# A change to a kernel

A Trainium2 kernel in raw Bass for eight cores. Each change is traced through the code before it is run; then its result is given, and at the end why.

## The inputs

From the reference program:

~~~python
kernel_name = 'mk_sandwich_d1_jaxref_2048_db4f90'
def setup_inputs(seed: int = 0):
    np.random.seed(seed)
    _w = jnp.asarray
    def _L0_attn_setup():
        import jax, jax.numpy as jnp
        import numpy as np
        N_HEADS = 32
        N_KV_HEADS = 8
        ROPE_THETA = 10000.0
        def _rope(x):
            B, S, H, D = x.shape
            inv_freq = 1.0 / ROPE_THETA ** (jnp.arange(0, D, 2, dtype=jnp.float32) / D)
            ang = jnp.arange(S, dtype=jnp.float32)[:, None] * inv_freq[None, :]
            cos = jnp.cos(ang)[None, :, None, :].astype(x.dtype)
            sin = jnp.sin(ang)[None, :, None, :].astype(x.dtype)
            x1 = x[..., 0::2]
            x2 = x[..., 1::2]
            r1 = x1 * cos - x2 * sin
            r2 = x1 * sin + x2 * cos
            return jnp.stack([r1, r2], axis=-1).reshape(B, S, H, D)
        key = jax.random.key(seed)
        ks = jax.random.split(key, 5)
        dim, kv_dim = (2048, 512)
        B, S = (2, 1024)
        s = 0.02
        return {'x': jax.random.normal(ks[0], (B, S, dim), dtype=jnp.float32), 'wq': jax.random.normal(ks[1], (dim, dim), dtype=jnp.float32) * s, 'wk': jax.random.normal(ks[2], (dim, kv_dim), dtype=jnp.float32) * s, 'wv': jax.random.normal(ks[3], (dim, kv_dim), dtype=jnp.float32) * s, 'wo': jax.random.normal(ks[4], (dim, dim), dtype=jnp.float32) * s}
    _L0_attn_in = _L0_attn_setup()
    def _L0_ffn_setup():
        import jax, jax.numpy as jnp
        import numpy as np
        @jax.custom_vjp
        def ste_sign(x):
            return jnp.sign(x)
        def _ste_fwd(x):
            return (jnp.sign(x), None)
        def _ste_bwd(_, g):
            return (g,)
        ste_sign.defvjp(_ste_fwd, _ste_bwd)
        D_MODEL = 2048
        D_HIDDEN = 8192
        key = jax.random.key(seed)
        k_x, k_up, k_dn = jax.random.split(key, 3)
        x = jax.random.normal(k_x, (2, 2048, D_MODEL), dtype=jnp.float32)
        up_weight = jax.random.normal(k_up, (D_HIDDEN, D_MODEL), dtype=jnp.float32) * 0.02
        down_weight = jax.random.normal(k_dn, (D_MODEL, D_HIDDEN), dtype=jnp.float32) * 0.02
        up_scale = jnp.ones((D_HIDDEN,), dtype=jnp.float32)
        down_scale = jnp.ones((D_MODEL,), dtype=jnp.float32)
        output_scale = jnp.ones((1,), dtype=jnp.float32)
        return {'x': x, 'up_weight': up_weight, 'down_weight': down_weight, 'up_scale': up_scale, 'down_scale': down_scale, 'output_scale': output_scale}
    _L0_ffn_in = _L0_ffn_setup()
    _d = {
        "L0_attn_x": _L0_attn_in["x"],
        "L0_attn_wq": _L0_attn_in["wq"],
        "L0_attn_wk": _L0_attn_in["wk"],
        "L0_attn_wv": _L0_attn_in["wv"],
        "L0_attn_wo": _L0_attn_in["wo"],
        "L0_ffn_up_weight": _L0_ffn_in["up_weight"],
        "L0_ffn_down_weight": _L0_ffn_in["down_weight"],
        "L0_ffn_up_scale": _L0_ffn_in["up_scale"],
        "L0_ffn_down_scale": _L0_ffn_in["down_scale"],
        "L0_ffn_output_scale": _L0_ffn_in["output_scale"],
    }
    _x0 = _d["L0_attn_x"]
    _d["L0_attn_x"] = jax.random.normal(jax.random.fold_in(jax.random.key(seed), 1), (2, 4096, 2048), dtype=_x0.dtype)
    del _x0
    return _d
~~~

## The kernel

This version passes the check below. Parts that the changes do not touch are left out, as marked.

~~~python
import numpy as np
from contextlib import ExitStack
import concourse.bass as bass
import concourse.mybir as mybir
from concourse.bass_utils import run_bass_kernel_spmd
F32 = mybir.dt.float32
BF16 = mybir.dt.bfloat16
FP8 = mybir.dt.float8e4
AF = mybir.ActivationFunctionType
ALU = mybir.AluOpType
PAIRS = [(8 * pp + j, 8 * pp + 4 + j) for pp in range(4) for j in range(4)]
ORDER = (2, 3, 4, 5, 6, 7, 0, 1)
KEYS = [4 * g + i for g in (0, 2, 3, 4, 5, 6, 7, 1) for i in range(4)]
# ... lines 14 to 66 stand in the diff
    x = nc.dram_tensor("x", [4096, 2048], F32, kind="ExternalInput")
    wq = nc.dram_tensor("wq", [2048, 2048], F32, kind="ExternalInput")
    wk = nc.dram_tensor("wk", [512, 2048], F32, kind="ExternalInput")
    wv = nc.dram_tensor("wv", [256, 4096], F32, kind="ExternalInput")
    wo = nc.dram_tensor("wo", [512, 8192], F32, kind="ExternalInput")
    upw = nc.dram_tensor("upw", [4096, 4096], F32, kind="ExternalInput")
    dnw = nc.dram_tensor("dnw", [4096, 4096], F32, kind="ExternalInput")
    ups = nc.dram_tensor("ups", [128, 64], F32, kind="ExternalInput")
    dns = nc.dram_tensor("dns", [1, 2048], F32, kind="ExternalInput")
    outsc = nc.dram_tensor("outsc", [1, 1], F32, kind="ExternalInput")
    tabs = nc.dram_tensor("tabs", [1024, 1024], F32, kind="ExternalInput")
    ident = nc.dram_tensor("ident", [128, 128], F32, kind="ExternalInput")
    out = nc.dram_tensor("out", [1024, 2048], F32, kind="ExternalOutput")
    xr2sp = nc.dram_tensor("xr2sp", [1024, 2048], F32, kind="Internal")
    xnsp = nc.dram_tensor("xnsp", [1024, 8192], BF16, kind="Internal")
    scr_up = nc.dram_tensor("scr_up", [4096, 4096], FP8, kind="Internal")
    scr_dn = nc.dram_tensor("scr_dn", [4096, 4096], FP8, kind="Internal")
    g = ExitStack()
    BASE = 16512
    def at(name, kb, n, dt):
        return nc.alloc_sbuf_tensor_at(name, [128, n], dt, offset=BASE + int(kb * 1024))
    KT = at("KT", 0, 4 * 4096, BF16)
    VT = at("VT", 32, 4 * 4096, BF16)
    QA = at("QA", 64, 16 * 512, BF16)
    xnT0 = at("xnT0", 80, 16 * 512, BF16)
    R1 = at("R1", 96, 16 * 512, BF16)
# ... lines 93 to 99 stand in the diff
    ups_sb = at("ups_sb", 200.5, 64, F32)
# ... lines 101 to 108 stand in the diff
    junk = [at("junk0", 73, 2048, BF16), at("junk1", 172, 2048, BF16)]
# ... lines 110 to 136 stand in the diff
    def hid(hc):
        t, o = ((hidt[0], hc) if hc < 32 else (hidt[1], hc - 32) if hc < 40
                else (hidt[2], hc - 40) if hc < 48 else (hidt[3], hc - 48))
        return t[:, o * 512:(o + 1) * 512]
    def fbank(c):
        if c >= FIRST_UB:
# ... lines 143 to 156 stand in the diff
             "dnr", "c_dns", "dsc", "nv3", "ln3", "rs3", "o1", "o2",
             "xo0", "xo1", "xo2", "xo3", "so")
    S = {}
    for n in names:
        S[n] = g.enter_context(nc.semaphore(n))
    rope_no = {}
    for j, gr in enumerate(ORDER):
        for pp in range(2):
            rope_no["k", pp, gr] = len(rope_no) + 1
    for ch in CH:
        if ch[0] in "kq":
            rope_no[ch] = len(rope_no) + 1
    q_order = [ch for ch in CH if ch[0] == "q"]
    reload = []
    for gr, behind in ((7, ("v", 1, 1)), (2, ("v", 6, 1)), (3, ("v", 7, 1)), (4, ("v", 2, 1)),
                       (5, ("v", 3, 1)), (3, ("k", 3, 5)), (2, ("k", 3, 4)), (7, ("k", 3, 3)),
                       (6, ("k", 3, 2)), (1, ("k", 3, 7))):
# ... lines 174 to 176 left out
    for i, (gr, behind) in enumerate(reload):
# ... lines 178 to 182 left out
    for prior, ch in zip(users, users[1:]):
        if prior[2] != ch[2]:
            retab.append((ch[2], prior))
        tab_no[ch] = 4 + len(retab)
    for pi in range(16):
        tab_no["q", 1, pi] = 4 + len(retab)
    def sync_prog(e):
        e.dma_start(out=ups_sb[:], in_=ups[:]).then_inc(S["c_sm"], 16)
        e.dma_start(out=os_sb[:], in_=outsc.ap().to_broadcast([128, 1])).then_inc(S["c_sm"], 16)
        for i in range(32):
            gr, j = ORDER[i // 4], i // 4
            if i >= 4:
                e.wait_ge(S["nrm"], i - 3)
            e.dma_start(out=xb[i % 4][:], in_=x[gr * 512 + (i % 4) * 128:gr * 512 + (i % 4 + 1) * 128, :]
                        ).then_inc(S["xl%d" % (i % 4)], 16)
# ... lines 198 to 206 stand in the diff
                        e.wait_ge(S["spl1"], 16 * 4)
# ... lines 208 to 240 stand in the diff
                up_load(e, k)
        for k in range(32):
# ... lines 243 to 248 left out
        for k in range(8):
            e.dma_start(out=dnr[k][:], in_=scr_dn[(24 + k) * 128:(25 + k) * 128, :]
# ... lines 251 to 253 left out
    def table(e, j):
        if j >= 2:
            e.wait_ge(S["ro"], 2 * (j - 1))
        e.dma_start(out=tab[j % 2][:], in_=tabs[ORDER[j] * 128:(ORDER[j] + 1) * 128, :]
                    ).then_inc(S["tb%d" % (j % 2)], 16)
    def up_load(e, k):
        q = k % 32
        if k < 4:
            e.wait_ge(S["fdone"], NO["w", 3, 3] + 1)
        else:
            e.wait_ge(S["fdone"], NO["u", (k - 4) // 32, 2 * ((k - 4) % 32) + 1] + 1)
        if k < 32:
            e.wait_ge(S["f0s0"], 16 * (q + 1))
            e.wait_ge(S["f0s1"], 16 * (q + 1))
        e.dma_start(out=upb[k % 4][:], in_=scr_up[q * 128:(q + 1) * 128, :]
                    ).then_inc(S["up%d" % (k % 4)], 16)
# ... lines 270 to 276 stand in the diff
            r = k - 4
            if r % 8 == 7:
# ... lines 279 to 281 left out
        e.dma_start(out=dnb[k % 4][:], in_=scr_dn[q * 128:(q + 1) * 128, :]
                    ).then_inc(S["dn%d" % (k % 4)], 16)
    def gpsimd_prog(e):
        e.dma_start(out=id_bf[:], in_=ident[:]).then_inc(S["c_id"], 16)
# ... lines 286 to 290 left out
        for j, gr in enumerate(ORDER):
            if gr:
                e.wait_ge(S["tpE"], 8 * (j + 1))
                e.dma_start(out=xnsp[gr * 128:(gr + 1) * 128, :], in_=xnT(gr)[:]
                            ).then_inc(S["spl%d" % (gr % 2)], 16)
# ... lines 296 to 301 left out
            if j == 4:
                e.dma_start(out=wk_sb[3][:], in_=wk[384:512, :]).then_inc(S["w_k23"], 16)
# ... lines 304 to 340 stand in the diff
        pi = qi % 16
        e.dma_start(out=wq_sb[qi % 2][:], in_=wq[pi * 128:(pi + 1) * 128, :]
                    ).then_inc(S["wq%d" % (qi % 2)], 16)
    def f0_load(e, i):
        w = upw if i < 64 else dnw
        q, hf = (i % 64) // 2, i % 2
        if i >= 2:
            e.wait_ge(S["fb"], i - 1)
        e.dma_start(out=f0i[hf][:], in_=w[q * 128:(q + 1) * 128, hf * 2048:(hf + 1) * 2048]
                    ).then_inc(S["f0l%d" % hf], 16)
    def tensor_prog(e):
        def transposes(i):
            e.wait_ge(S["nrm"], i + 1)
            for h in range(2):
                if i >= 1:
                    e.wait_ge(S["tpE"], 2 * (i - 1) + h + 1)
                dst = bank(h).bitcast(BF16)
# ... lines 358 to 361 left out
        def v_tile(i):
            gr = ORDER[i // 4]
# ... lines 364 to 373 left out
        def k_group(j, pp):
            gr = ORDER[j]
# ... lines 376 to 381 left out
            for dc in range(16):
                m = e.matmul(bank(2 + i % 2), wk_sb[pp][:, dc * 128:(dc + 1) * 128],
                             xnT(gr)[:, dc * 512:(dc + 1) * 512], start=(dc == 0), stop=(dc == 15))
            m.then_inc(S["kmm"], 1)
        def fill(c, k):
            kind, a, b = CH[c]
            dst = bank(fbank(c))
            if k == 0:
                if FIRST_TB <= c < FIRST_TB + 4:
# ... lines 391 to 398 stand in the diff
                    if (a - 1, b) in have:
                        e.wait_ge(S["r%d" % (b % 2)], 16 * have[a - 1, b])
                m = e.matmul(dst, wk_sb[a][:, k * 128:(k + 1) * 128], xnT(b)[:, k * 512:(k + 1) * 512],
                             start=(k == 0), stop=(k == 15))
                end = k == 15
            elif kind == "v":
                if k == 0:
                    e.wait_ge(S["w_v23"], 16)
                half, tl = k // 8, 2 * b + k // 8
                for dc in range(2 * (k % 8), 2 * (k % 8) + 2):
                    m = e.matmul(dst[:, half * 256:(half + 1) * 256],
                                 xnT(a)[:, dc * 512 + tl * 128:dc * 512 + (tl + 1) * 128],
                                 wv_sb[1][:, dc * 256:(dc + 1) * 256],
                                 start=(dc == 0), stop=(dc == 15))
                end = k == 15
            elif kind == "q":
                qi = 16 * a + b
                if k == 0:
                    e.wait_ge(S["wq%d" % (qi % 2)], 16 * (qi // 2 + 1))
                    if a == 1 and b == 0:
                        e.wait_ge(S["r1"], 16 * have[2, 1])
                src = R1 if a else xnT0
                m = e.matmul(dst, wq_sb[qi % 2][:, k * 128:(k + 1) * 128], src[:, k * 512:(k + 1) * 512],
                             start=(k == 0), stop=(k == 15))
# ... lines 423 to 447 stand in the diff
                             xn2T[:, k * 512:(k + 1) * 512], start=(k == 0), stop=(k == 15))
                end = k == 15
            if end:
                m.then_inc(S["fdone"], 1)
        def score(m):
            u, s = m // 32, m % 32
            kc, pi = KEYS[s], u % 16
            pp, qt = pi // 4, (QB if u >= 16 else QA)
            if s == 0:
# ... lines 457 to 463 stand in the diff
                             KT[r:r + 64, pp * 4096 + kc * 128:pp * 4096 + (kc + 1) * 128],
                             qt[r:r + 64, pi * 512:(pi + 1) * 512], start=True, stop=True)
            t.then_inc(S["sc"], 1)
# ... lines 467 to 492 stand in the diff
            transposes(i)
# ... lines 494 to 499 left out
        for k in range(16):
            fill(0, k)
        v_tile(31)
        k_group(7, 0)
# ... lines 504 to 521 stand in the diff
        for half in range(2):
            for dq in range(4):
                bk = 4 * ((dq + half) % 2)
                if half == 1 and dq == 3:
                    e.wait_ge(S["dnr"], 16 * 8)
                    for tl in range(4):
                        e.wait_ge(S["dev"], 16 + 4 + tl + 1)
                        for hc in range(64):
                            m = e.matmul(bank(bk + tl), hid(hc)[:, tl * 128:(tl + 1) * 128],
                                         dnr[hc // 8][:, (hc % 8) * 512:(hc % 8 + 1) * 512],
                                         start=(hc == 0), stop=(hc == 63))
                        m.then_inc(S["dd"], 1)
                    continue
                if half == 0 and dq == 0:
# ... lines 536 to 542 stand in the diff
                    L = 32 * half + 8 * dq + k
                    e.wait_ge(S["dn%d" % (L % 4)], 16 * (L // 4 + 1))
                    for hh in range(8):
                        hc = 8 * k + hh
                        for tl in range(4):
                            if hc == 0 and (dq >= 2 or (half == 1 and dq == 0)):
                                e.wait_ge(S["dev"], 16 * half + 4 * (dq - 2) + tl + 1)
                            m = e.matmul(bank(bk + tl), hid(hc)[:, tl * 128:(tl + 1) * 128],
                                         dnb[L % 4][:, hh * 512:(hh + 1) * 512],
                                         start=(hc == 0), stop=(hc == 63))
                            if hc == 63:
# ... lines 554 to 561 stand in the diff
                        fill(c, k)
    def scalar_prog(e):
        def rstd(dst, tmp, var, scale, ln, rs, k):
            e.activation(tmp, var, AF.Ln, bias=epsb[:], scale=scale).then_inc(ln, 1)
            e.wait_ge(ln, k + 1)
            e.activation(dst, tmp, AF.Exp, scale=-0.5).then_inc(rs, 1)
# ... lines 568 to 600 left out
        e.wait_ge(S["kmm"], 16)
# ... lines 602 to 615 stand in the diff
                if i == 0:
                    e.wait_ge(S["xn2"], 4)
                else:
                    e.wait_ge(S["xr2"], 4 + i)
                e.dma_start(out=xa[2][:], in_=x[(4 + i) * 128:(5 + i) * 128, :]).then_inc(S["xaB"], 16)
                rstd_1(4 + i)
# ... lines 622 to 626 left out
        e.wait_ge(S["fev"], FIRST_UB)
        e.wait_ge(S["xst"], 16 * 8)
        for tl in range(2):
            xo_load(e, tl)
        for tl in range(4):
# ... lines 632 to 635 left out
        for tl in range(4, 6):
            xo_load(e, tl)
        e.wait_ge(S["fdone"], NCH)
        for tl in range(6, 8):
            xo_load(e, tl)
        for tl in range(4, 8):
            rstd_3(tl)
            out_store(e, tl)
    def xo_load(e, tl):
        if tl >= 2 and tl < 6:
            e.wait_ge(S["o2"], tl - 1)
        e.dma_start(out=xo[tl][:], in_=xr2sp[tl * 128:(tl + 1) * 128, :]
                    ).then_inc(S["xo%d" % (tl if tl < 2 else tl % 2 if tl < 6 else tl - 4)], 16)
# ... lines 649 to 651 left out
    def vector_prog(e):
        rc = [0]
# ... lines 654 to 660 stand in the diff
            e.tensor_tensor(t[:, 512:1024], t[:, 512:1024], tab[tb][:, 512:1024],
                            ALU.mult).then_inc(S["rp"], 1)
            e.wait_ge(S["rp"], k + 1)
            e.tensor_tensor(dst, t[:, 0:512], t[:, 512:1024], ALU.add).then_inc(S["ro"], 1)
# ... lines 665 to 676 left out
        def evac_t(i):
            j, gr, tl = i // 4, ORDER[i // 4], i % 4
# ... lines 679 to 693 left out
        def rope_k(i):
            j, pp = i // 2, i % 2
            gr = ORDER[j]
# ... lines 697 to 701 left out
        def evac(c):
            kind, a, b = CH[c]
            src = bank(fbank(c))
            e.wait_ge(S["fdone"], c + 1)
# ... lines 706 to 710 left out
            elif kind == "q":
                if a:
                    e.wait_ge(S["tb1"], 16 * tab_no["q", 1, b])
                rope(src, a, (QB if a else QA)[:, b * 512:(b + 1) * 512], S["fev"], c + 1)
            elif kind == "v":
                kc = 4 * a + 2 * b
                for p in range(2):
                    t = e.tensor_copy(
                        VT[:, (2 + p) * 4096 + kc * 128:(2 + p) * 4096 + (kc + 2) * 128
                           ].rearrange("p (t c) -> p t c", c=128),
                        src.rearrange("p (t a c) -> p t a c", a=2, c=128)[:, :, p, :])
                t.then_inc(S["fev"], 1)
            elif kind == "w":
                s, tl = a % 4, 4 * (a // 4) + b
                o = (b * 4 + s) * 6
# ... lines 726 to 743 stand in the diff
            e.wait_ge(S["swp"], u + 1)
# ... lines 745 to 755 stand in the diff
            e.wait_ge(S["f0l%d" % hf], 16 * (i // 2 + 1))
            e.tensor_scalar(f0i[hf][:], f0i[hf][:], -TINY, TINY, ALU.max, ALU.min).then_inc(S["fa"], 1)
            e.wait_ge(S["fa"], i + 1)
            if i >= 2:
                e.wait_ge(S["f0s%d" % hf], 16 * (i // 2))
            e.tensor_scalar(f0o[hf][:], f0i[hf][:], HUGE, None, ALU.mult, saturate=False
                            ).then_inc(S["fb"], 1)
        def mean_1(tl):
            o, b = (tl % 4) * 4, (tl % 4) * 24
            e.wait_ge(S["fev"], NO["w", 4 * (tl // 4) + 3, tl % 4] + 1)
            e.bn_aggr(agg[:, o:o + 2], bns[:, b:b + 24]).then_inc(S["nvA"], 1)
# ... lines 767 to 771 left out
        def stats_2(tl, h):
            e.wait_ge(S["xr2"], tl + 1)
            for s in range(2 * h, 2 * h + 2):
                o = 96 + ((tl % 4) * 4 + s) * 6
                t = e.bn_stats(bns[:, o:o + 6], y1[tl][:, s * 512:(s + 1) * 512])
            t.then_inc(S["bn2"], 1)
            if h == 1:
                o, b = 16 + (tl % 4) * 4, 96 + (tl % 4) * 24
                e.wait_ge(S["bn2"], 2 * tl + 2)
                e.bn_aggr(agg[:, o:o + 2], bns[:, b:b + 24]).then_inc(S["nv2"], 1)
        def norm_2(tl):
            o = 16 + (tl % 4) * 4
# ... lines 784 to 791 stand in the diff
                            ALU.subtract, ALU.mult).then_inc(S["xn2"], 1)
        def evac_d(i):
            half, dq, tl = i // 16, (i % 16) // 4, i % 4
            bk = 4 * ((dq + half) % 2) + tl
            y = yd[4 * half + tl][:, dq * 512:(dq + 1) * 512]
            o = 192 + (tl * 4 + dq) * 6
            e.wait_ge(S["dd"], i + 1)
            e.tensor_tensor(y, bank(bk), dnsb[:, dq * 512:(dq + 1) * 512], ALU.mult).then_inc(S["dev"], 1)
            e.wait_ge(S["dev"], i + 1)
            e.bn_stats(bns[:, o:o + 6], y).then_inc(S["bnA"], 1)
        def mean_3(tl):
            o, b = 32 + (tl % 4) * 4, 192 + (tl % 4) * 24
            e.wait_ge(S["bnA"], 16 * (tl // 4) + 12 + tl % 4 + 1)
            e.bn_aggr(agg[:, o:o + 2], bns[:, b:b + 24]).then_inc(S["nv3"], 1)
# ... lines 806 to 810 left out
        def add_3(tl):
            slot, cnt = (tl, 1) if tl < 2 else (tl % 2, tl // 2 + 1) if tl < 6 else (tl - 4, 1)
            e.wait_ge(S["o1"], tl + 1)
            e.wait_ge(S["xo%d" % slot], 16 * cnt)
            e.tensor_tensor(yd[tl][:], yd[tl][:], xo[tl][:], ALU.add).then_inc(S["o2"], 1)
        e.memset(epsb[:], 1e-5).then_inc(S["memset"], 1)
        e.memset(ones[:], 1.0).then_inc(S["memset"], 1)
# ... lines 818 to 831 left out
        evac(0)
# ... lines 833 to 869 stand in the diff
                mean_1(4 + i)
            if 1 <= i <= 4:
                tl = 3 + i
                centre(tl)
                e.wait_ge(S["xaB"], 16 * i)
                e.wait_ge(S["z"], tl + 1)
                e.tensor_tensor(y1[tl][:], y1[tl][:], xa[2][:], ALU.add).then_inc(S["xr2"], 1)
                stats_2(tl, 0)
                stats_2(tl, 1)
# ... lines 879 to 902 left out
        for tl in range(4):
# ... lines 904 to 929 left out
def make_in_maps(L0_attn_x, L0_attn_wq, L0_attn_wk, L0_attn_wv, L0_attn_wo,
# ... lines 931 to 936 left out
    wo = np.asarray(L0_attn_wo)[cols, :].reshape(16, 128, 4, 512).transpose(2, 1, 0, 3)
# ... lines 938 to 955 left out
        in_maps.append(dict(shared, x=np.ascontiguousarray(xr), tabs=_tables(qc)))
# ... lines 957 to 966 left out
~~~

## The check

Each version is built for the chip and then run in the instruction-level simulator with its race detector on. The run must end, and the outputs must be finite and agree with the reference within bounds. A version can fail by a data race, a semaphore race, a deadlock, NaN or inf, wrong values, a read of memory that it has not written, or a refusal by the build. The simulator fills memory that was never written with NaN and refuses most reads of bytes that still belong to an earlier tile.

## Change 1, to the kernel above

~~~diff
--- before.py
+++ after.py
@@ -14,53 +14,56 @@
 PASS1 = (1, 0, 6, 7, 2, 3, 4, 5)
 PASS2 = (0, 5, 4, 3, 2, 7, 6, 1)
 STEPS = 1024
-RING = 6
+WINDOWS = 128
+RING = 11
 TINY = 2.0 ** -126
 HUGE = 2.0 ** 126
 SWAP = [i ^ 1 for i in range(32)]
 def plan():
     chains = [("q", 0, 0)]
+    room = [[] for _ in range(WINDOWS)]
+    when = {}
+    def put(ch, w):
+        room[w].append(len(chains))
+        when[ch] = w
+        chains.append(ch)
+    w = 0
     for j, gr in enumerate(PASS1):
-        chains += [("q", 0, j + 1), ("k", 2, gr), ("v", gr, 0), ("v", gr, 1)]
+        for ch in (("q", 0, j + 1), ("k", 2, gr), ("v", gr, 0), ("v", gr, 1)):
+            put(ch, w)
+            w += 1
     for j, gr in enumerate(PASS2):
-        chains.append(("k", 3, gr))
+        put(("k", 3, gr), w)
+        w += 1
         if j < 7:
-            chains.append(("q", 0, 9 + j))
-    chains += [("q", 1, pi) for pi in range(16)]
-    chains += [("w", s, tl) for s in range(4) for tl in range(4)]
-    chains += [("t", tl, b) for tl in range(4) for b in range(4)]
-    chains += [("u", 0, hc) for hc in range(64)]
-    work = [[] for _ in range(STEPS)]
-    done = [[] for _ in range(STEPS)]
-    when = {chains[0]: -1}
-    c, k = 1, 0
-    for n in range(STEPS):
-        room = 0 if n % 2 or (n >= 256 and n % 32 == 0) else 4
-        while room and c < len(chains):
-            kind, a, b = chains[c]
-            if k == 0:
-                if kind == "w" and n < 526:
-                    break
-                if kind == "t" and n < when["w", 3, a] + 17:
-                    break
-                if kind == "u" and b == 0 and n < when["t", 3, 3] + 4:
-                    break
-            work[n].append((c, k))
-            k += 1
-            room -= 1
-            if k == (1 if kind == "t" else 16):
-                done[n].append(c)
-                when[chains[c]] = n
-                c, k = c + 1, 0
-    rest = c if k == 0 else c + 1
-    tail = [] if k == 0 else [(c, i) for i in range(k, 16)]
+            put(("q", 0, 9 + j), w)
+            w += 1
+    for pi in range(16):
+        put(("q", 1, pi), w + (1 if pi == 15 else 0))
+        w += 1
+    w = 66
+    for s in range(4):
+        for tl in range(4):
+            put(("w", s, tl), w)
+            w += 1
+    for tl in range(4):
+        for b in range(2):
+            put(("t", tl, b), when["w", 3, tl] + 4)
+    w = when["t", 3, 1] + 1
+    for hc in range(64):
+        if w < WINDOWS:
+            put(("u", 0, hc), w)
+        else:
+            chains.append(("u", 0, hc))
+        w += 1
+    rest = 1 + sum(len(r) for r in room)
     chains += [("w", 4 + s, tl) for s in range(4) for tl in range(4)]
-    chains += [("t", 4 + tl, b) for tl in range(4) for b in range(4)]
+    chains += [("t", 4 + tl, b) for tl in range(4) for b in range(2)]
     chains += [("u", 1, hc) for hc in range(64)]
-    return chains, work, done, when, tail, rest
+    return chains, room, when, rest
 def build_nc():
     nc = bass.Bass("TRN2", target_bir_lowering=False)
-    CH, WORK, DONE, WHEN, TAIL, REST = plan()
+    CH, ROOM, WHEN, REST = plan()
     NO = {ch: c for c, ch in enumerate(CH)}
     NCH = len(CH)
     FIRST_TB, FIRST_UB = NO["t", 4, 0], NO["u", 1, 0]
@@ -93,7 +96,7 @@
     R0 = at("R0", 112, 16 * 512, BF16)
     QB = at("QB", 112, 16 * 512, BF16)
     tab = [at("tab0", 176, 1024, F32), at("tab1", 180, 1024, F32)]
-    rt = [at("rt0", 184, 1024, F32), at("rt1", 188, 1024, F32)]
+    rt = at("rt", 184, 1024, F32)
     wq_sb = [at("wq0", 192, 2048, BF16), at("wq1", 196, 2048, BF16)]
     id_bf = at("id_bf", 200, 128, BF16)
     ones = at("ones", 200.25, 128, BF16)
@@ -101,8 +104,8 @@
     epsb = at("epsb", 200.75, 1, F32)
     os_sb = at("os_sb", 200.8125, 1, F32)
     st = at("st", 201, 64, F32)
-    bns = at("bns", 201.5, 3 * 4 * 4 * 6, F32)
-    agg = at("agg", 203, 64, F32)
+    bns = at("bns", 201.25, 3 * 4 * 4 * 6, F32)
+    agg = at("agg", 202.5, 64, F32)
     xb = [at("xb0", 16, 2048, F32), at("xb1", 24, 2048, F32),
           at("xb2", 48, 2048, F32), at("xb3", 56, 2048, F32)]
     xn = [at("xn0", 65, 2048, BF16), at("xn1", 69, 2048, BF16)]
@@ -110,27 +113,27 @@
     wk_sb = [at("wk0", 128, 2048, BF16), at("wk1", 132, 2048, BF16),
              at("wk2", 144, 2048, BF16), at("wk3", 148, 2048, BF16)]
     wv_sb = [at("wv01", 136, 4096, BF16), at("wv23", 152, 4096, BF16)]
-    ex = at("ex", 128, RING * 1024, BF16)
+    ex = [at("ex%d" % i, o, 1024, BF16)
+          for i, o in enumerate((128, 130, 132, 134, 136, 138, 174, 188, 190, 203.25, 205.25))]
     pvs = at("pvs", 140, 512, F32)
     sms = at("sms", 142, 512, F32)
     f0i = [at("f0i0", 160, 2048, BF16), at("f0i1", 164, 2048, BF16)]
     f0o = [at("f0o0", 168, 2048, FP8), at("f0o1", 170, 2048, FP8)]
     swp = at("swp", 172, 512, F32)
-    rcp = at("rcp", 174, 512, F32)
-    pan = [at("pan0", 144, 8192, BF16), at("pan1", 184, 8192, BF16),
-           at("pan2", 8, 8192, BF16), at("pan3", 40, 8192, BF16)]
+    pan = [[at("pan%d%d" % (i, h), o, 4096, BF16) for h, o in enumerate(two)]
+           for i, two in enumerate(((144, 152), (176, 192), (8, 16), (40, 48)))]
     y1 = [at("y1_%d" % i, o, 2048, F32) for i, o in enumerate((80, 88, 96, 104, 128, 136, 160, 168))]
-    xa = [at("xa0", 176, 2048, F32), at("xa1", 32, 2048, F32), at("xaB", 176, 2048, F32)]
-    xn2 = [at("xn2_%d" % i, o, 2048, BF16) for i, o in enumerate((0, 4, 0, 4, 16, 20, 128, 132))]
+    xa = [at("xa0", 0, 2048, F32), at("xa1", 32, 2048, F32), at("xaB", 184, 2048, F32)]
+    xn2 = [at("xn2_%d" % i, o, 2048, BF16) for i, o in enumerate((184, 184, 184, 184, 16, 20, 128, 132))]
     xn2T = at("xn2T", 144, 16 * 512, BF16)
-    upb = [at("upb%d" % i, 184 + 4 * i, 4096, FP8) for i in range(4)]
+    upb = [at("upb%d" % i, o, 4096, FP8) for i, o in enumerate((176, 180, 192, 196))]
     hidt = [at("hid_a", 80, 32 * 512, BF16), at("hid_b", 0, 8 * 512, BF16),
             at("hid_c", 32, 8 * 512, BF16), at("hid_d", 64, 16 * 512, BF16)]
     dnb = [at("dnb%d" % i, o, 4096, FP8) for i, o in enumerate((24, 28, 56, 60))]
     dnsb = at("dnsb", 8, 2048, F32)
     yd = [at("yd%d" % i, o, 2048, F32) for i, o in enumerate((40, 48, 112, 120, 128, 136, 160, 168))]
     dnr = [at("dnr%d" % i, o, 4096, FP8) for i, o in enumerate((40, 44, 48, 52, 112, 116, 120, 124))]
-    xo = [at("xo%d" % i, o, 2048, F32) for i, o in enumerate((176, 16, 176, 16, 176, 16, 184, 192))]
+    xo = [at("xo%d" % i, o, 2048, F32) for i, o in enumerate((184, 16, 184, 16, 184, 16, 176, 192))]
     P = g.enter_context(nc.psum_tensor("P", [128, 4096], F32))
     def bank(b):
         return P[:, b * 512:(b + 1) * 512]
@@ -143,14 +146,16 @@
             return (c - FIRST_UB) % 4
         if c >= FIRST_TB:
             return (c - FIRST_TB) % 4
-        return 6 + c % 2
+        if c >= REST:
+            return 4 + c % 2
+        return 7
     def xnT(gr):
         return xnT0 if gr == 0 else (R1 if gr % 2 else R0)
     names = ("c_id", "c_sm", "memset", "w_v01", "w_k01", "w_k23", "w_v23",
              "xl0", "xl1", "xl2", "xl3", "mn", "sq", "nv", "ln", "rs", "nrm", "tpT", "tpE",
              "kmm", "kfr", "vmm", "vv", "spl0", "spl1", "tb0", "tb1", "rp", "ro",
              "wq0", "wq1", "r0", "r1", "sc", "ex", "pv", "sm", "pvev", "smev", "swp", "sum",
-             "rcp", "ao", "fdone", "fev", "fa", "fb", "f0l0", "f0l1", "f0s0", "f0s1",
+             "iv", "ao", "fdone", "fev", "fa", "fb", "f0l0", "f0l1", "f0s0", "f0s1",
              "wo0", "wo1", "bnA", "nvA", "lnA", "rsA", "z", "xa0", "xa1", "xaB", "xr2", "xst",
              "bn2", "nv2", "ln2", "rs2", "xn2",
              "up0", "up1", "up2", "up3", "dn0", "dn1", "dn2", "dn3", "dnf", "dd", "dev",
@@ -198,9 +203,14 @@
             if i % 4 == 1 and i >= 5:
                 table(e, j - 1)
         table(e, 7)
-        for n in range(STEPS):
+        for w in range(WINDOWS):
+            scr = scr_up if w < 64 else scr_dn
+            q, hf = (w % 64) // 2, w % 2
+            e.wait_ge(S["fb"], w + 1)
+            e.dma_start(out=scr[q * 128:(q + 1) * 128, hf * 2048:(hf + 1) * 2048],
+                        in_=f0o[hf][:]).then_inc(S["f0s%d" % hf], 16)
             for k, (gr, behind) in enumerate(reload):
-                if WHEN[behind] == n:
+                if WHEN[behind] == w:
                     e.wait_ge(S["fdone"], NO[behind] + 1)
                     if k == 0:
                         e.wait_ge(S["spl0"], 16 * 3)
@@ -208,33 +218,24 @@
                     e.dma_start(out=xnT(gr)[:], in_=xnsp[gr * 128:(gr + 1) * 128, :]
                                 ).then_inc(S["r%d" % (gr % 2)], 16)
             for gr, prior in retab:
-                if WHEN[prior] + 1 == n:
+                if WHEN[prior] == w:
                     e.wait_ge(S["ro"], rope_no[prior])
                     e.dma_start(out=tab[1][:], in_=tabs[gr * 128:(gr + 1) * 128, :]
                                 ).then_inc(S["tb1"], 16)
-            if n % 8 == 6:
-                i = n // 8
-                scr = scr_up if i < 64 else scr_dn
-                q, hf = (i % 64) // 2, i % 2
-                e.wait_ge(S["fb"], i + 1)
-                e.dma_start(out=scr[q * 128:(q + 1) * 128, hf * 2048:(hf + 1) * 2048],
-                            in_=f0o[hf][:]).then_inc(S["f0s%d" % hf], 16)
             for tl in range(4):
-                if n == WHEN["w", 3, tl] - 12 + 14 * (tl % 2):
-                    if tl == 0:
-                        e.wait_ge(S["ro"], rope_no["q", 1, 15])
-                    elif tl == 1:
-                        e.wait_ge(S["sm"], 16 * 20)
+                if w == max(80, WHEN["w", 3, tl] + 1):
+                    if tl < 2:
+                        e.wait_ge(S["sm"], 4 * 20)
                     else:
                         e.wait_ge(S["xr2"], tl - 1)
                     e.dma_start(out=xa[tl % 2][:], in_=x[tl * 128:(tl + 1) * 128, :]
                                 ).then_inc(S["xa%d" % (tl % 2)], 16)
-                if n == WHEN["w", 3, tl] + 9:
+                if w == WHEN["w", 3, tl] + 3:
                     e.wait_ge(S["xr2"], tl + 1)
                     e.dma_start(out=xr2sp[tl * 128:(tl + 1) * 128, :], in_=y1[tl][:]
                                 ).then_inc(S["xst"], 16)
             for k in range(32):
-                if n == (WHEN["w", 3, 3] + 2 + k if k < 4 else WHEN.get(("u", 0, 2 * (k - 4) + 1), -1)):
+                if w == (WHEN["w", 3, 3] + 2 if k < 4 else WHEN.get(("u", 0, 2 * (k - 4) + 1), -1)):
                     up_load(e, k)
         for k in range(32):
             if k >= 4 and ("u", 0, 2 * (k - 4) + 1) not in WHEN:
@@ -270,7 +271,7 @@
     def dn_load(e, k):
         q = k % 32
         if k == 0:
-            e.wait_ge(S["sm"], 16 * 32)
+            e.wait_ge(S["sm"], 4 * 32)
             e.wait_ge(S["f0s0"], 16 * 64)
             e.wait_ge(S["f0s1"], 16 * 64)
         if k >= 4:
@@ -304,37 +305,39 @@
         f0_load(e, 0)
         f0_load(e, 1)
         wq_load(e, 2)
-        for n in range(STEPS):
+        for w in range(WINDOWS):
+            if w + 2 < WINDOWS:
+                f0_load(e, w + 2)
             for qi in range(3, 32):
-                if WHEN[q_order[qi - 2]] == n:
+                if WHEN.get(q_order[qi - 2], -1) == w:
                     wq_load(e, qi)
-            if n % 8 == 6 and n // 8 + 2 < 128:
-                f0_load(e, n // 8 + 2)
-            if n == WHEN["k", 3, 1] + 1:
+            if w == WHEN["k", 3, 1] + 1:
                 e.wait_ge(S["fdone"], NO["k", 3, 1] + 1)
-                e.dma_start(out=pan[0][:], in_=wo[0:128, :]).then_inc(S["wo0"], 16)
-            if n == WHEN["q", 1, 15] + 2:
+                wo_load(e, 0, 0)
+            if w == WHEN["q", 1, 15]:
                 e.wait_ge(S["ro"], rope_no["q", 1, 15])
-                e.dma_start(out=pan[1][:], in_=wo[128:256, :]).then_inc(S["wo1"], 16)
+                wo_load(e, 1, 1)
             for s in range(2):
-                if n == WHEN["w", s, 3] + 1:
+                if w == WHEN["w", s, 3]:
                     e.wait_ge(S["fdone"], NO["w", s, 3] + 1)
-                    e.dma_start(out=pan[s][:], in_=wo[(2 + s) * 128:(3 + s) * 128, :]
-                                ).then_inc(S["wo%d" % s], 16)
+                    wo_load(e, s, 2 + s)
             for tl in range(4):
-                if n == WHEN["w", 3, tl] + 5:
+                if w == WHEN["w", 3, tl] + 2:
                     e.wait_ge(S["z"], tl + 1)
                     e.wait_ge(S["xa%d" % (tl % 2)], 16 * (tl // 2 + 1))
                     e.tensor_tensor(y1[tl][:], y1[tl][:], xa[tl % 2][:], ALU.add).then_inc(S["xr2"], 1)
-        e.wait_ge(S["sm"], 16 * 32)
-        e.dma_start(out=pan[2][:], in_=wo[0:128, :]).then_inc(S["wo0"], 16)
-        e.dma_start(out=pan[3][:], in_=wo[128:256, :]).then_inc(S["wo1"], 16)
+        e.wait_ge(S["sm"], 4 * 32)
+        wo_load(e, 2, 0)
+        wo_load(e, 3, 1)
         for s in range(2):
             e.wait_ge(S["fdone"], NO["w", 4 + s, 3] + 1)
-            e.dma_start(out=pan[2 + s][:], in_=wo[(2 + s) * 128:(3 + s) * 128, :]
-                        ).then_inc(S["wo%d" % s], 16)
+            wo_load(e, 2 + s, 2 + s)
         e.wait_ge(S["fdone"], NO["w", 6, 3] + 1)
         e.dma_start(out=dnsb[:], in_=dns.ap().to_broadcast([128, 2048])).then_inc(S["c_dns"], 16)
+    def wo_load(e, slot, s):
+        for h in range(2):
+            e.dma_start(out=pan[slot][h][:], in_=wo[s * 128:(s + 1) * 128, h * 4096:(h + 1) * 4096]
+                        ).then_inc(S["wo%d" % (slot % 2)], 16)
     def wq_load(e, qi):
         if qi >= 2:
             e.wait_ge(S["fdone"], NO[q_order[qi - 2]] + 1)
@@ -391,8 +394,10 @@
                     e.wait_ge(S["dev"], 9 + c - FIRST_TB)
                 elif FIRST_TB + 4 <= c:
                     e.wait_ge(S["fev"], c - 3)
-                elif c >= 2:
+                elif c >= REST:
                     e.wait_ge(S["fev"], c - 1)
+                elif c >= 1:
+                    e.wait_ge(S["fev"], c)
             if kind == "k":
                 if k == 0:
                     e.wait_ge(S["w_k23"], 32)
@@ -423,25 +428,25 @@
                 end = k == 15
             elif kind == "w":
                 if k == 0:
-                    e.wait_ge(S["wo%d" % (a % 2)], 16 * (a // 2 + 1))
+                    e.wait_ge(S["wo%d" % (a % 2)], 32 * (a // 2 + 1))
                     if b == 0 and a % 4 == 0:
                         e.wait_ge(S["ao"], 16 * (a // 4 + 1))
                 src, pn = (QB, pan[2 + a % 2]) if a >= 4 else (QA, pan[a % 2])
                 m = e.matmul(dst, src[:, k * 512 + b * 128:k * 512 + (b + 1) * 128],
-                             pn[:, k * 512:(k + 1) * 512], start=(k == 0), stop=(k == 15))
+                             pn[k // 8][:, (k % 8) * 512:(k % 8 + 1) * 512], start=(k == 0), stop=(k == 15))
                 end = k == 15
             elif kind == "t":
                 e.wait_ge(S["xn2"], a + 1)
-                for j in range(4):
-                    dc = 4 * b + j
-                    m = e.matmul(dst[:, j * 128:(j + 1) * 128], xn2[a][:, dc * 128:(dc + 1) * 128],
-                                 id_bf[:], start=True, stop=True)
+                for j in range(8):
+                    dc = 8 * b + j
+                    m = e.transpose(dst.bitcast(BF16)[:, j * 128:(j + 1) * 128],
+                                    xn2[a][:, dc * 128:(dc + 1) * 128], id_bf[:])
                 end = True
             else:
                 L = 32 * a + b // 2
                 if k == 0:
                     if b == 0:
-                        e.wait_ge(S["fev"], NO["t", 4 * a + 3, 3] + 1)
+                        e.wait_ge(S["fev"], NO["t", 4 * a + 3, 1] + 1)
                     if b % 2 == 0:
                         e.wait_ge(S["up%d" % (L % 4)], 16 * (L // 4 + 1))
                 m = e.matmul(dst, upb[L % 4][:, (b % 2) * 2048 + k * 128:(b % 2) * 2048 + (k + 1) * 128],
@@ -457,7 +462,7 @@
                 e.wait_ge(S["ro"], rope_no["q", u // 16, pi])
             if s % 4 == 0 and pi % 4 == 0 and u < 16:
                 e.wait_ge(S["ro"], rope_no["k", pp, kc // 4])
-            b = (m % 2) * 1024
+            b = (m % 3) * 1024
             for h in range(2):
                 r = 64 * h
                 t = e.matmul(P[:, b + h * 512:b + (h + 1) * 512],
@@ -467,26 +472,36 @@
         def values(n):
             u, s = n // 32, n % 32
             pp = (u % 16) // 4
-            if s == 1 and u >= 1:
+            if s == 0 and u >= 1:
                 e.wait_ge(S["pvev"], u)
-            if s % 4 == 1 and u == 8:
+            if u == 8:
                 e.wait_ge(S["fev"], NO["v", KEYS[s] // 4, 1] + 1)
-            for m in (n - 1, n):
+            for m in range(n, n + 4):
                 kc = KEYS[m % 32]
                 for h in range(2):
-                    t = e.matmul(P[64 * h:64 * h + 64, 2048:2560],
+                    t = e.matmul(P[64 * h:64 * h + 64, 3072:3584],
                                  VT[:, pp * 4096 + kc * 128 + 64 * h:pp * 4096 + kc * 128 + 64 * h + 64],
-                                 ex[:, (m % RING) * 1024 + h * 512:(m % RING) * 1024 + (h + 1) * 512],
+                                 ex[m % RING][:, h * 512:(h + 1) * 512],
                                  start=(m % 32 == 0), stop=(m % 32 == 31))
             t.then_inc(S["pv"], 1)
-            if s == 1 and u >= 1:
-                e.wait_ge(S["smev"], u)
-            for i in range(4):
-                m, h = n - 1 + i % 2, i // 2
-                t = e.matmul(P[32 * i:32 * i + 32, 2560:3072], ones[:, 32 * i:32 * i + 32],
-                             ex[:, (m % RING) * 1024 + h * 512:(m % RING) * 1024 + (h + 1) * 512],
-                             start=(s == 1), stop=(s == 31))
+        def sums(w):
+            e.wait_ge(S["fev"], 1 + sum(len(ROOM[v]) for v in range(w + 1)))
+            for m in range(8 * w, 8 * w + 8, 2):
+                for i in range(4):
+                    t = e.matmul(P[32 * i:32 * i + 32, 3584:4096], ones[:, 32 * i:32 * i + 32],
+                                 ex[(m + i % 2) % RING][:, (i // 2) * 512:(i // 2 + 1) * 512],
+                                 start=(m % 8 == 0), stop=(m % 8 == 6))
             t.then_inc(S["sm"], 1)
+        def behind(w, half):
+            for c in ROOM[w]:
+                if half == 0 and c == ROOM[w][0] and w >= 1:
+                    e.wait_ge(S["smev"], w)
+                if CH[c][0] == "t":
+                    if CH[c][2] == half:
+                        fill(c, 0)
+                else:
+                    for k in range(8 * half, 8 * half + 8):
+                        fill(c, k)
         e.wait_ge(S["c_id"], 16)
         e.wait_ge(S["memset"], 2)
         for i in range(32):
@@ -504,18 +519,23 @@
         k_group(7, 1)
         e.wait_ge(S["kfr"], 16)
         e.wait_ge(S["vv"], 32)
-        score(0)
-        score(1)
-        for n in range(STEPS):
-            e.wait_ge(S["ex"], n + 1)
-            if n + 2 < STEPS:
-                score(n + 2)
-            if n % 2 == 1:
-                values(n)
-            for c, k in WORK[n]:
-                fill(c, k)
-        for c, k in TAIL:
-            fill(c, k)
+        for m in range(3):
+            score(m)
+        for p in range(STEPS // 2):
+            w, j = p // 4, p % 4
+            for m in (2 * p + 3, 2 * p + 4):
+                if m < STEPS:
+                    e.wait_ge(S["ex"], m - 2)
+                    score(m)
+            if j % 2 == 0:
+                behind(w, j // 2)
+            else:
+                e.wait_ge(S["ex"], 2 * p + 2)
+                values(2 * p - 2)
+            if j == 3:
+                if not ROOM[w]:
+                    e.wait_ge(S["smev"], w)
+                sums(w)
         for c in range(REST, FIRST_TB):
             for k in range(16):
                 fill(c, k)
@@ -536,7 +556,7 @@
                     e.wait_ge(S["fev"], FIRST_TB)
                 if half == 0 and dq == 1:
                     e.wait_ge(S["pvev"], 32)
-                    e.wait_ge(S["smev"], 32)
+                    e.wait_ge(S["smev"], WINDOWS)
                 if half == 1 and dq <= 1:
                     e.wait_ge(S["fev"], NCH)
                 for k in range(8):
@@ -554,8 +574,8 @@
                                 m.then_inc(S["dd"], 1)
                         if k < 7 and hh == 7:
                             m.then_inc(S["dnf"], 1)
-                        if half == 0 and dq == 3 and hc % 4 == 3:
-                            fill(FIRST_TB + hc // 4, 0)
+                        if half == 0 and dq == 3 and hc % 8 == 7:
+                            fill(FIRST_TB + hc // 8, 0)
             if half == 0:
                 for c in range(FIRST_UB, NCH):
                     for k in range(16):
@@ -602,14 +622,13 @@
         for n in range(STEPS):
             e.wait_ge(S["sc"], n + 1)
             if n >= RING:
-                e.wait_ge(S["sm"], (n - RING) // 2 + 1)
-            e.activation(ex[:, (n % RING) * 1024:(n % RING + 1) * 1024],
-                         P[:, (n % 2) * 1024:(n % 2 + 1) * 1024], AF.Exp,
+                e.wait_ge(S["sm"], (n - RING) // 8 + 1)
+            e.activation(ex[n % RING][:], P[:, (n % 3) * 1024:(n % 3 + 1) * 1024], AF.Exp,
                          bias=-20.0, scale=0.125).then_inc(S["ex"], 1)
             for tl in range(4):
-                if n == WHEN["w", 3, tl] + 3:
+                if n == 8 * (WHEN["w", 3, tl] + 1) + 3:
                     rstd_1(tl)
-                if n == WHEN["w", 3, tl] + 13:
+                if n == 8 * (WHEN["w", 3, tl] + 3) + 3:
                     rstd_2(tl)
         for i in range(5):
             if i < 4:
@@ -654,7 +673,9 @@
         def rope(src, tb, dst, free, free_count):
             k = rc[0]
             rc[0] += 1
-            t = rt[k % 2]
+            t = rt
+            if k >= 1:
+                e.wait_ge(S["ro"], k)
             e.tensor_tensor(t[:, 0:512], src, tab[tb][:, 0:512], ALU.mult)
             e.stream_shuffle(t[:, 512:1024], src, SWAP).then_inc(free, 1)
             e.wait_ge(free, free_count)
@@ -726,18 +747,27 @@
                 e.bn_stats(bns[:, o:o + 6], src)
                 e.tensor_copy(y1[tl][:, s * 512:(s + 1) * 512], src).then_inc(S["fev"], 1)
             elif kind == "t":
-                e.tensor_copy(bass.AP(xn2T, 4 * b * 512 + (a % 4) * 128, [[16 * 512, 128], [512, 4], [1, 128]]),
-                              src.rearrange("p (c t) -> p c t", t=128)).then_inc(S["fev"], 1)
+                e.tensor_copy(bass.AP(xn2T, 8 * b * 512 + (a % 4) * 128, [[16 * 512, 128], [512, 8], [1, 128]]),
+                              src.bitcast(BF16).rearrange("p (c t) -> p c t", t=128)).then_inc(S["fev"], 1)
             else:
                 e.tensor_scalar(hid(b), src, ups_sb[:, b:b + 1], 0.0, ALU.mult, ALU.max
                                 ).then_inc(S["fev"], 1)
         def take(u):
-            e.wait_ge(S["pv"], 16 * (u + 1))
-            e.tensor_copy(pvs[:], bank(4)).then_inc(S["pvev"], 1)
-            e.wait_ge(S["sm"], 16 * (u + 1))
-            e.tensor_copy(sms[:], bank(5)).then_inc(S["smev"], 1)
+            e.wait_ge(S["pv"], 8 * (u + 1))
+            if u >= 1:
+                e.wait_ge(S["ao"], u)
+            e.tensor_copy(pvs[:], bank(6)).then_inc(S["pvev"], 1)
+        def take_sums(w):
+            e.wait_ge(S["sm"], w + 1)
+            if w % 4 == 0:
+                if w >= 1:
+                    e.wait_ge(S["sum"], w // 4)
+                e.tensor_copy(sms[:], bank(7)).then_inc(S["smev"], 1)
+            else:
+                e.wait_ge(S["smev"], w)
+                e.tensor_tensor(sms[:], sms[:], bank(7), ALU.add).then_inc(S["smev"], 1)
         def add_sums(u):
-            e.wait_ge(S["smev"], u + 1)
+            e.wait_ge(S["smev"], 4 * u + 4)
             for i in range(4):
                 t = e.tensor_copy(swp[32 * i:32 * i + 32, :], sms[32 * (i ^ 1):32 * (i ^ 1) + 32, :])
             t.then_inc(S["swp"], 1)
@@ -745,11 +775,11 @@
             e.tensor_tensor(swp[:], swp[:], sms[:], ALU.add).then_inc(S["sum"], 1)
         def invert(u, h):
             e.wait_ge(S["sum"], u + 1)
-            e.reciprocal(rcp[:, h * 256:(h + 1) * 256], swp[:, h * 256:(h + 1) * 256]).then_inc(S["rcp"], 1)
+            e.reciprocal(swp[:, h * 256:(h + 1) * 256], swp[:, h * 256:(h + 1) * 256]).then_inc(S["iv"], 1)
         def scale(u):
             pi = u % 16
-            e.wait_ge(S["rcp"], 2 * u + 2)
-            e.tensor_tensor((QB if u >= 16 else QA)[:, pi * 512:(pi + 1) * 512], pvs[:], rcp[:],
+            e.wait_ge(S["iv"], 2 * u + 2)
+            e.tensor_tensor((QB if u >= 16 else QA)[:, pi * 512:(pi + 1) * 512], pvs[:], swp[:],
                             ALU.mult).then_inc(S["ao"], 1)
         def sign(i):
             hf = i % 2
@@ -784,8 +814,8 @@
             e.wait_ge(S["rs2"], tl + 1)
             if tl == 0:
                 e.wait_ge(S["sc"], 32 * 20)
-            if tl in (2, 3):
-                e.wait_ge(S["fdone"], NO["t", tl - 2, 3] + 1)
+            if tl in (1, 2, 3):
+                e.wait_ge(S["fdone"], NO["t", tl - 1, 1] + 1)
             if tl >= 6:
                 e.wait_ge(S["xst"], 16 * 5)
             e.tensor_scalar(xn2[tl][:], y1[tl][:], agg[:, o:o + 1], agg[:, o + 3:o + 4],
@@ -833,37 +863,42 @@
         rope_k(14)
         rope_k(15)
         e.wait_ge(S["c_sm"], 32)
-        for n in range(STEPS):
-            u, s = n // 32 - 1, n % 32
+        for w in range(WINDOWS):
+            u, wi = w // 4 - 1, w % 4
+            if wi == 0 and u >= 0:
+                take(u)
+            if w >= 1:
+                take_sums(w - 1)
+            sign(w)
             if u >= 0:
-                if s == 0:
-                    take(u)
-                elif s == 1:
+                if wi == 0:
                     add_sums(u)
-                elif s in (2, 4):
-                    invert(u, s // 2 - 1)
-                elif s == 6:
+                if wi == 1:
+                    invert(u, 0)
+                if wi == (1 if u == 15 else 2):
+                    invert(u, 1)
+                if wi == (1 if u == 15 else 3):
                     scale(u)
-            for c in DONE[n]:
+            for c in ROOM[w]:
                 evac(c)
             for tl in range(4):
                 b = WHEN["w", 3, tl]
-                if n == b:
+                if w == b:
                     mean_1(tl)
-                if n == b + 4:
+                if w == b + 1:
                     centre(tl)
-                if n in (b + 9, b + 10):
-                    stats_2(tl, n - b - 9)
-                if n == b + 14:
+                if w == b + 2:
+                    stats_2(tl, 0)
+                    stats_2(tl, 1)
+                if w == b + 3:
                     norm_2(tl)
-            if n % 8 == 5:
-                sign(n // 8)
         take(31)
+        take_sums(WINDOWS - 1)
         add_sums(31)
         invert(31, 0)
         invert(31, 1)
         scale(31)
-        for c in range(REST - (1 if TAIL else 0), FIRST_TB):
+        for c in range(REST, FIRST_TB):
             evac(c)
         for i in range(6):
             if i < 4:
~~~

### Trace

1. The diff, in order.
- `plan()`: packs chains into 128 windows (`ROOM`, `WHEN`, `REST`). `RING` goes 6 to 11.
- Map: single `rt` at 184. `bns` and `agg` move. `ex` becomes 11 separate 2 KiB tiles. `rcp` goes. `pan` is split in halves. `xa0` moves to 0, `xaB` to 184, `xn2_0..3` to 184; `upb` and `xo` move.
- `fbank`: bank 7 in the main loop, 4/5 from `REST`. Semaphore `rcp` becomes `iv`.
- Sync: window loop for scratch stores, reloads, tables, `xa`, `xr2sp` and `up_load`; `sm` counts rescaled.
- GpSimd: window loop, `wo_load` in two halves (32 per slot).
- Tensor: scores in three bank pairs, `values` in bank 6, `sums` in bank 7 per window, bf16 transposes for "t".
- Scalar: ring wait and `rstd` positions.
- Vector: `rope` waits on `ro`, `take_sums` accumulates, in-place reciprocal, window loop.

2. Plan. PASS1 fills windows 0-31 and PASS2 32-46. ("q",1,0..14) take 47-61 and pi 15 takes 63. "w" takes 66-81, so `WHEN["w",3,tl]` = 78..81. "t" takes 82..85, two each. "u" runs from 86 to 127 (42 chains) and 22 remain. Chain numbers rise with windows, so the `fev` counts are monotone.

3. Space. The top tile, ex10 at 205.25, ends at 207.25 KiB: 16512 + 212224 = 228736, below 229376. `bns` is 1152 bytes, 201.25 to 202.375, and `agg` runs 202.5 to 202.75. Both fit.

4. Do three score pairs clash? Score m writes pair m%3 and waits `ex` >= m-2, which means exp m-3 is done. Banks 0-5 are scores, 6 values, 7 fills and sums. The initial scores follow `kfr` 16 and `vv` 32. The bank of `v_tile` is on left-out lines, so chain 0 in bank 7 beside `v_tile(31)` cannot be settled from print.

5. Bank 7 shared by fills and sums. The first fill of window w waits `smev` w, and an empty window does so before `sums`. Later fills wait `fev` c. `sums(w)` waits `fev` for all of ROOM up to w. Window 82 holds two "t" chains; the second waits for the evacuation of the first. Window 0: chain 1 waits `fev` 1. The handoff closes.

6. Ring and deadlock. Exp n reuses the slot of n-11 and waits `sm` >= (n-11)//8+1, the window holding n-11. `sums(w)` needs exp 8w+7, which needs `sm` >= w, from `sums(w-1)`. Exp 8w+10 also needs only w. Score 8w+11 is issued after `sums(w)` and needs exp 8w+8. No cycle there.

7. Window loops across queues. Vector window 80: `sign(80)` precedes `stats_2(0)`, which waits `xr2` 1. GpSimd window 80 passes `f0_load(82)` on `fb` 81, then waits `z` 1 (centre, window 79) and `xa0`, which sync issues in window 80 after `sm` 80, already met by `sums(79)`. `rstd_1(0)` stands at exp 8*79+3 and needs `mean_1(0)` from window 78; `rstd_2(0)` stands at exp 651 and needs `stats_2(0)` from window 80. Ordered without a cycle.

8. Moved SBUF tiles in the main loop. `xa0` at 0-8 covers KT pair 0, whose last use is unit 19; `sm` 80 follows the scores of unit 19. `xa1` at 32 covers VT pair 0; values precede the sums on the same tensor queue, and matmuls complete in order by the Trainium skill's TensorE page. pan1 halves at 176 and 192 replace tables and `wq`, after `ro` of ("q",1,15). `xn2_0..3` at 184 sits on `rt`, last used by that rope; each reuse waits `fdone` of ("t",tl-1,1).

9. New operands. A bf16 transpose of 8 by 128 columns fills 2 KiB, one bank, with even contiguous runs, and `xn2T` receives 8*b*512 onwards. `wo` waits are 32*(a//2+1), matching two 16-increments per load. `reciprocal` in place is followed by `iv` 2u+2. `take` waits `ao` u before rewriting `pvs`. These close.

10. `xaB` at 184, 2048 F32 = 8 KiB, covers 184-192. In the list `(128, 130, 132, 134, 136, 138, 174, 188, 190, ...)` ex7 is 188-190 and ex8 is 190-192, so `xa[2]` overlays both. Who orders the first `xaB` load after their last reads? In `scalar_prog`, directly after the STEPS loop: `if i == 0: e.wait_ge(S["xn2"], 4)`, then `e.dma_start(out=xa[2][:], ...)`. The line numbers leave nothing between the loop and this wait.

11. Does `xn2` 4 cover it? `norm_2(3)` runs in vector window 84, so the count is met some 43 windows before the loop ends. The other waits scalar has passed: exp 1023 waited `sc` 1024 and `sm` >= (1023-11)//8+1 = 127, which is `sums(126)`, reads up to m = 1015.

12. Last contents. 1023 = 93*11, so slot 0 holds 1023; 1019%11 = 7 and 1020%11 = 8. ex7 (m = 1019) is read by `values(1016)` and `sums(127)`; ex8 (m = 1020) by `values(1020)` and `sums(127)`. `values(1020)` waits `ex` 1024, raised by exp 1023, the very instruction after which scalar issues the DMA. `sums(127)` waits in addition for `fev` of window 127. Only `sm` 128 would show these reads done, and scalar does not wait for it before this load.

13. Is another chain hidden? Scalar's `sc` 1024 covers tensor work up to score 1023, issued at p = 510. `values(1020)` and `sums(127)` come at p = 511. So the DMA write to 188-192 and the tensor reads of the same bytes have no order between them. The old `xaB` at 176 lay outside the old `ex` at 128-140; the move creates the overlap.

14. The tail, briefly. From `REST`, banks 4/5 follow `ex` 1024. pan2/pan3 wait `sm` 128. `xo0` at 184 loads after `fev` FIRST_UB. Nothing earlier stands out.

15. Weighing. No build refusal or cycle appears on the printed lines. The unordered pair is the `xaB` load against the last reads of ex7 and ex8, present on every schedule because no semaphore joins them. The race detector is expected to report it before any wrong value is compared.

Verdict before the run: it fails with a data race (chance of passing: 5 in 100).

### Result

The version failed with a data race.

~~~text
RaceCondition: Single-core race (core 0)
READ(ex8_85) without proper synchronization with prior op WRITE(xaB_113) that updates xaB to 16, but this READ only waited on xaB >= 0. The prior op is SDMA packets on HWDGE queue of Activation (qActDynamicHW) engines 0,1,2,3,4,5,6,7,8,9,10,11,12,13,14,15 (#0 on engine 0).
Prior Instruction I-20443 : ACT DMACopy out=[dt.float32@xaB_113_set:[[2048, 128], [1, 2048]]] in=[dt.float32@x_set+1048576:[[2048, 128], [1, 2048]]] queue=qActDynamicHW mode=Copy oob_is_err=True cce_op=AluOpType.bypass single_packet=False ant_dge_precooked=True  update:S[xaB]+=16
Current Instruction I-13000 :  PE Matmult out=[dt.float32@P_set+3072:[[4096, 64], [1, 512]]] in=[dt.bfloat16@ex8_85_set:[[1024, 128], [1, 512]], dt.bfloat16@VT_44_set+12800:[[16384, 128], [1, 64]]] start_tensor_calc=False stop_tensor_calc=False tile_size=(128, 64) tile_position=(0, 0) 
~~~

## Trying a fix

Step 10 found it, and steps 11 to 13 bear it out: `WRITE(xaB_113)` is I-20443, and the unordered `READ(ex8_85)` is I-13000, a matmul of `values(1020)`. The first load has to wait for `sm` 128, which also covers ex7 and `sums(127)`.

~~~diff
--- before.py
+++ after.py
@@ -635,4 +635,5 @@
                 if i == 0:
                     e.wait_ge(S["xn2"], 4)
+                    e.wait_ge(S["sm"], WINDOWS)
                 else:
                     e.wait_ge(S["xr2"], 4 + i)
~~~

`sums(127)` raises `sm` to 128 after its own reads and after `values(1020)` in the same tensor queue, so both late readers are covered. It needs exp 1023, already issued, and the `fev` count of window 127, which needs nothing scalar does after its loop, so no cycle arises. Later `xaB` loads follow `xr2`. The remaining risk is a second fault in the tail, where the left-out vector lines must match eight "t" chains. Chance of passing: 87 in 100.

The patched version passed the check.

The pass confirms that `sm` 128 orders the first `xaB` load behind the last reads of ex7 and ex8, and that the tail holds in the simulator, the left-out vector lines included; the patched version was not run on a chip. The patch cures the fault. It gives up only the freedom of that one load to start before `sums(127)` has ended. The check reports no other fault.

## Why change 1 failed

The rule comes from the code's waits and the message: a DMA write issued by one engine and another engine's read of the same bytes need a semaphore between them. Before the change none was needed here, since `xaB` at 176 lay outside `ex` at 128 to 140. By the Trainium skill's TensorE page matmuls complete in program order, so one count raised by `sums(127)` also covers `values(1020)`. Without it the results on a chip could be wrong too: the load may replace exponentials that PE is still reading (not run).

The trace in hindsight. The forecast before the first run was right. Steps 10 to 13 decided it, and their finding holds. Only the word "Only" in step 12 is too strong: `smev` 128, which vector raises after it has waited for `sm` 128, would show the reads done as well. The message names the pair on ex8; the ex7 half through `sums(127)` was not reported, but follows from the same lines.

Step 4 left open chain 0 beside `v_tile(31)` in bank 7, because `v_tile` is on left-out lines. The patched version leaves those banks alone and passes, so the check finds no fault there. Its pass also agrees with the space, window order, ring and bank handoffs of steps 3 and 5 to 9. No second fault showed.

To carry over. When a buffer is moved, or a ring is given other slots, so that the two share addresses, work out which last indices occupy the shared slots. Then check that the load waits, directly or through other waits, for a count raised after their final readers. A count from an earlier phase does not order it behind them.
